# A change to a kernel

A Trainium2 kernel in raw Bass. Each change is traced through the code before it is run; then its result is given, and at the end why.

## The inputs

From the reference program:

~~~python
kernel_name = 'mk_perceiver_d1_seqx_r2_6ea839'
~~~

The reference program's inputs, by name, type and shape:

~~~text
x: float32 [1, 512, 512]
ctx_1024: float32 [1, 8192, 512]
L0_xattn_Wq: float32 [512, 512]
L0_xattn_Wk: float32 [512, 512]
L0_xattn_Wv: float32 [512, 512]
L0_xattn_gru_wi: float32 [1536, 512]
L0_xattn_gru_wh: float32 [1536, 512]
L0_xattn_gru_bi: float32 [1536]
L0_xattn_gru_bh: float32 [1536]
L0_xattn_slot_norm_w: float32 [512]
L0_xattn_input_norm_w: float32 [512]
L0_attn_w_qkv: float32 [1536, 512]
L0_attn_w_out: float32 [512, 512]
L0_attn_q_norm_w: float32 [32]
L0_attn_k_norm_w: float32 [32]
L0_ffn_proj_w: float32 [6, 512]
L0_ffn_anchors: float32 [6, 6]
L0_ffn_routing_temp: float32 []
L0_ffn_w1: float32 [6, 512, 256]
L0_ffn_w2: float32 [6, 256, 512]
~~~

## The kernel

This version passes the check below. Parts that the changes do not touch are left out, as marked.

~~~python
from contextlib import ExitStack
import numpy as np
import concourse.bass as bass
from concourse import mybir
F32 = mybir.dt.float32
F16 = mybir.dt.float16
BF16 = mybir.dt.bfloat16
ALU = mybir.AluOpType
ACT = mybir.ActivationFunctionType
AX = mybir.AxisListType
P = 128
D = 512
C = D // P
K = 512
TT = K // P
# ... lines 16 to 19 left out
ITERS = 3
H = 16
HD = D // H
HG = H // 4
# ... lines 24 to 29 left out
SCALE = float(D) ** -0.5
# ... lines 31 to 36 left out
QK_UNITS = C
# ... lines 38 to 54 left out
S_MAX = 2.0 ** 14
# ... lines 56 to 65 left out
def slot_kernel(nc, x, ctx, wq, wk, wv, wi_t, wh_u, win_b, small, half, wqkv_t, wout_t, w1_t, w2,
                proj_t, out):
    stack = ExitStack()
    with stack:
        def sb(name, shape, dt=F32):
            return stack.enter_context(nc.sbuf_tensor(name, shape, dt))
        def sem(name):
            return stack.enter_context(nc.semaphore(name))
        pt_dram = nc.dram_tensor("pt_scratch", (NT, P, 2 * C * P), F16, kind="Internal").ap()
        wu_dram = nc.dram_tensor("weight_units", (UNITS, P, 2 * C * P), F16, kind="Internal").ap()
        pn = sb("pn", [P, NT * 2 * D], F16)
        pt = sb("pt", [P, RING, 2, C, P], F16)
        cx = sb("cx", [P, RING, D])
        wr = sb("wr", [P, WRING, 2, C, P], F16)
        h32 = sb("h32", [P, C, K])
        hs = sb("hs", [P, 2, C, K], F16)
# ... lines 82 to 91 left out
        st = sb("st", [P, 128])
# ... lines 93 to 96 left out
        def pn_tile(t, part):
            return pn[:, bass.ds(t * (2 * D) + part * D, D)]
        def pn_w(t, part, c):
            return pn[:, bass.ds(t * (2 * D) + part * D + c * P, P)]
# ... lines 101 to 103 left out
        base = NT * D
        GU = C * P
# ... lines 106 to 113 left out
        wiT = take(C * 3 * D).rearrange("p (c e) -> p c e", c=C)
        wv_s = take(C * D).rearrange("p (c e) -> p c e", c=C)
        wq_s = take(C * D).rearrange("p (c e) -> p c e", c=C)
        wk_s = take(C * D).rearrange("p (c e) -> p c e", c=C)
        wqk = take(C * D).rearrange("p (c e) -> p c e", c=C)
        winb = take(D)
        x_s = take(TT * D).rearrange("p (t d) -> p t d", t=TT)
        assert base >= 4 * D
# ... lines 122 to 125 left out
        att_t = region(0, 4 * GU).bitcast(F16).rearrange("p (g i a t) -> p g i a t", g=HG, i=TT, a=2)
        att16 = region(4 * GU, 4 * GU).bitcast(F16).rearrange("p (g i a d) -> p g i a d", g=HG, i=TT, a=2)
        att32 = [region((8 + n) * GU, GU).rearrange("p (i d) -> p i d", i=TT) for n in range(2)]
        TAIL_W = TAIL_UNITS * GU
        vals = [region(TAIL_W + i * TT * D, TT * D).rearrange("p (t d) -> p t d", t=TT) for i in range(6)]
        x1, xn, xnT, q_n, k_n, v_n = vals
        assert TAIL_W + 6 * TT * D <= NT * D
# ... lines 133 to 135 left out
        ka = region(TAIL_W + 3 * TT * D, 2 * TT * D).bitcast(F16).rearrange("p (h t) -> p h t", t=K)
        hs_flat, qu_flat = (b[:, :, :, :].rearrange("p a c k -> p (a c k)") for b in (hs, qu))
        h32_flat = h32[:, :, :].rearrange("p c k -> p (c k)")
        ea_flat = ea[:, :, :].rearrange("p a k -> p (a k)")
        v_high = region(TAIL_W + 5 * TT * D, TT * H * VW // 2).bitcast(F16).rearrange("p (t h d) -> p t h d", t=TT, h=H)
        v_low16 = hs_flat[:, 0:TT * D].rearrange("p (t h d) -> p t h d", t=TT, h=H)
        e32 = (region(TAIL_W + 2 * TT * D, PCOLS), qu_flat.bitcast(F32)[:, 0:PCOLS])
# ... lines 143 to 145 left out
        qk3 = [ea_flat[:, n * 768:(n + 1) * 768].bitcast(F16).rearrange("p (h a d) -> p h a d", h=H, a=3) for n in range(2)]
        rope_t = wr[:, :, :, :, :].bitcast(F32).rearrange("p s a c k -> p (s a c k)")[:, 0:7 * D].rearrange("p (s d) -> p s d", s=7)
        banks = stack.enter_context(nc.psum_tensor("banks", [P, 8 * 512], F32))
        ps_all = banks[:, :]
        ps = [ps_all[:, i * 512:(i + 1) * 512] for i in range(8)]
# ... lines 151 to 159 left out
        vec = sem("vec_step")
# ... lines 161 to 197 left out
        x1_in = sem("x1_in")
        y_set, out_stored = sem("y_set"), sem("out_stored")
        back_turned, xn_set, xn_turned = (sem(n) for n in ("back_turned", "xn_set", "xn_turned"))
        PASSES = ((0, 3, 0), (3, 6, 1), (6, 9, 2), (9, 10, 3))
        def tail_src(k, g, j):
# ... lines 203 to 205 left out
            return w[j * P:(j + 1) * P, bass.ds((g - first) * D, D)] if k < 3 else w[j * P:(j + 1) * P, :]
        TAIL_SET = 6
# ... lines 208 to 212 left out
        s_mm, s_max, m_set, m_turned, m_kept = (
            sem(n) for n in ("s_mm", "s_max", "m_set", "m_turned", "m_kept"))
        st_mm, e_set, p_high, p_low_first, pv_mm, att_set, att_high, att_low = (
            sem(n) for n in ("st_mm", "e_set", "p_high", "p_low_first", "pv_mm", "att_set", "att_high", "att_low"))
        att_in = [sem(f"att_in{g}") for g in range(HG)]
# ... lines 218 to 221 left out
        qk3_high, qk3_low, qk_turned, qk_kept = (sem(n) for n in ("qk3_high", "qk3_low", "qk_turned", "qk_kept"))
        v_high_set, v_low_set, tail_set = (sem(n) for n in ("v_high_set", "v_low_set", "tail_set"))
        o_mm = sem("o_mm")
        z_mm, router_exps, l_sub, w_set, w_turned, wT_kept = (
            sem(n) for n in ("z_mm", "router_exps", "l_sub", "w_set", "w_turned", "wT_kept"))
        h_mm, h_act, wb_mm, hw_set, y_mm = (sem(n) for n in ("h_mm", "h_act", "wb_mm", "hw_set", "y_mm"))
        LEAD_T = 3
        LEAD_S = RING
        pickers_set = sem("pickers_set")
        xh_high, xh_low = sem("xh_high"), sem("xh_low")
# ... lines 232 to 237 stand in the diff
        slot_stats = diag[:, 0, 0:2 * TT * 6].rearrange("p (i k s) -> p i k s", i=TT, k=2)
        rb16 = rb[0:W3, 0:K // 2].bitcast(F16)
# ... lines 240 to 245 stand in the diff
        H_BANK = [(ps[4], ps[5], ps[1], ps[2])[q] if q < 4 else ps[4 + q % 2] for q in range(12)]
        O_BANK = (ps[4], ps[5], ps[6], ps[3])
        T_BANK = (ps[4:8], (ps[0], ps[1], ps[2], ps[7]))
        GELU = (ea[:, 0], ea[:, 1], qu_flat.bitcast(F32)[:, 0:K], qu_flat.bitcast(F32)[:, K:2 * K])
        S_BANK = ps[4:7]
        ST_BANK = ps[0:3]
        PV_BANK = (ps[3], ps[7])
        def qk_halves(n, half):
            i = n % TT
# ... lines 255 to 276 left out
        def _(sp):
# ... lines 278 to 285 left out
            for gt in range(3):
                if gt == 2:
                    sp.dma_start(x_s, x[0].rearrange("(t p) d -> p t d", p=P)).then_inc(x_in, 16)
                e = slice(gt * D, (gt + 1) * D)
# ... lines 290 to 293 left out
            def load_ctx(g, j):
                sp.dma_start(cx[:, j, :], ctx_v[:, bass.ds((g * RING + j) * D, D)]).then_inc(cx_in[j], 16)
# ... lines 296 to 309 left out
            def turn_tile(g, j):
# ... lines 311 to 315 left out
                sp.dma_start_transpose(pt[:, j].rearrange("p a c e -> p (a c) e"), pn[:, bass.ds((g * RING + j) * (2 * D), 2 * D)])                    .then_inc(pt_in[j], 16)
# ... lines 317 to 350 left out
            for w in range(2):
                sp.dma_start(aw[:, w * HD:(w + 1) * HD],
# ... lines 353 to 368 left out
            load_units(2, 0, QK_UNITS)
            sp.wait_ge(cx_sq, NT + TAIL_UNITS)
            tiles(sp, lambda g, j: load_pt(2, g, j), 0, 1)
            for first, last, k in PASSES:
                def load_split(g, j):
                    load_pt(2, g, j)
                    sp.wait_ge(part_low, NT + g * RING + j - (2 * RING - 1))
                    sp.dma_start(cx[:, j, :], tail_src(k, g - 1, j)).then_inc(cx_in[j], 16)
                tiles(sp, load_split, first + 1, last + 1)
            tiles(sp, lambda g, j: load_pt(2, g, j), PASSES[-1][1] + 1)
            load_units(2, QK_UNITS, UNITS)
            for g in range(HG):
                sp.wait_ge(att_low, g + 1)
                sp.dma_start_transpose(att_t[:, g].rearrange("p i a t -> p (i a) t"),
                                       att16[:, g].rearrange("p i a d -> p (i a d)")).then_inc(att_in[g], 16)
            for i in range(TT):
                sp.wait_ge(y_set, i + 1)
                sp.dma_start(out[0, i * P:(i + 1) * P, :], x1[:, i]).then_inc(out_stored, 16)
            sp.wait_ge(out_stored, 16 * TT)
        @block.gpsimd
        def _(pool):
            pool.memset(ones[:, :], 1.0).then_inc(ones_set, 1)
            pool.memset(st[:, 0:1], -0.5).then_inc(ones_set, 1)
            pool.memset(st[:, 1:2], EPS / S_X ** 2).then_inc(ones_set, 1)
            pool.memset(st[:, 2:3], EPS).then_inc(ones_set, 1)
            pool.memset(aw[:, 80:84], 0.0).then_inc(ones_set, 1)
# ... lines 395 to 401 left out
            def iteration(it, first):
# ... lines 403 to 406 left out
                def row_scale(g, j):
                    pool.wait_ge(cx_sq, g * RING + j + 1)
                    pool.tensor_tensor(st[:, 44 + j:45 + j], st[:, 40 + j:41 + j], st[:, 1:2], ALU.add).then_inc(cx_ms, 1)
# ... lines 410 to 423 left out
                if it == 1:
                    for first_g, last_g, k in PASSES:
                        def add_square(g, j):
# ... lines 427 to 429 left out
                            pool.tensor_tensor(aw[:, 80 + k:81 + k], aw[:, 80 + k:81 + k], aw[:, 84 + j:85 + j], ALU.add)\
# ... lines 431 to 433 left out
                    power(aw[:, 88:92], aw[:, 92:96], 4, pool_pow)
# ... lines 435 to 441 left out
            pool.dma_start(x1, x[0].rearrange("(t p) d -> p t d", p=P)).then_inc(x1_in, 16)
# ... lines 443 to 445 left out
            power(aw[:, 65:66], aw[:, 66:67], 1, aw_pow)
            pool.wait_ge(aw_pow, 1)
            for n in range(4):
                pool.memset(ka[96:P, 4 * n:4 * n + 4], S_MAX).then_inc(tail_set, 1)
            pool.wait_ge(tail_set, 4)
            pool.memset(v_high[:, :, :, HD:HD + 1], 1.0).then_inc(tail_set, 1)
            pool.memset(junk[:, :], 0.0).then_inc(tail_set, 1)
            pool.wait_ge(tail_set, TAIL_SET)
# ... lines 454 to 458 left out
            def head_add(n):
                pool.wait_ge(qk_raw, n + 1)
                rot = rope_t[:, n % 2]
                pool.tensor_tensor(rot, rot, rope_t[:, SWAP[n % 2]], ALU.add).then_inc(qk_rot, 1)
            def head_scale(n):
# ... lines 464 to 466 left out
                rot = rope_t[:, n % 2].rearrange("p (h d) -> p h d", h=H)
                pool.tensor_tensor(rot, rot, rope_t[:, 5, o + 32:o + 32 + H].unsqueeze(2).to_broadcast([P, H, HD]), ALU.mult)\
                    .then_inc(qk_set, 1)
            def head_low(n):
# ... lines 471 to 473 left out
                pool.tensor_tensor(qk3[n % 2][:, :, at], rope_t[:, n % 2].rearrange("p (h d) -> p h d", h=H),
                                   qk3[n % 2][:, :, 0], ALU.subtract).then_inc(qk3_low, 1)
            for n in range(2 * TT):
                if n == 0:
                    head_add(0)
                head_scale(n)
                if n + 1 < 2 * TT:
                    head_add(n + 1)
                head_low(n)
            def low_p(h):
                a, b = P_SPAN[1]
                pool.wait_ge(e_set, 2 * h + 2)
                pool.wait_ge(p_high, 2 * h + 2)
# ... lines 487 to 494 stand in the diff
            def split_high(dst, src, scale, done):
                act.activation(dst, src, ACT.Copy, scale=scale).then_inc(done, 1)
            def square_slots(c):
                act.activation(slot_squares[c], h32[:, c], ACT.Square).then_inc(slot_sq, 1)
            act.wait_ge(consts_in, 64)
            act.wait_ge(wqk_kept, C)
            act.activation(ea[:, :, :], wqk, ACT.Square, accum_out=st[:, 20:21]).then_inc(wqk_sq, 1)
            def put_slots():
                for c in range(C):
# ... lines 504 to 506 left out
                    split_high(hs[:, 0, c], h32[:, c], S_X, slots_high)
# ... lines 508 to 540 left out
            def iteration(it, first):
# ... lines 542 to 548 left out
                def square_unit(g, j):
# ... lines 550 to 552 left out
                    act.activation(junk[:, :], cx[:, j, :], ACT.Square, accum_out=aw[:, 84 + j:85 + j]).then_inc(cx_sq, 1)
                def unit_half(g, j):
# ... lines 555 to 557 left out
                    act.activation(pn_tile(n, 0), cx[:, j, :], ACT.Copy, scale=aw[:, 92 + k:93 + k]).then_inc(part_high, 1)
                def square(g, j):
                    act.wait_ge(cx_in[j], 16 * g + 16)
                    act.activation(junk[:, :], cx[:, j, :], ACT.Square, scale=D ** -0.5 / S_X, accum_out=st[:, 40 + j:41 + j]).then_inc(cx_sq, 1)
# ... lines 562 to 611 left out
                def high_slots(c):
                    split_high(hs[:, 0, c], h32[:, c], S_X, slots_high)
# ... lines 614 to 649 left out
            def head_high(n):
# ... lines 651 to 653 left out
                src = rope_t[:, n % 2].rearrange("p (h d) -> p h d", h=H).unsqueeze(2).to_broadcast([P, H, 2, HD])
                to = qk3[n % 2][:, :, 0:3:2] if n < TT else qk3[n % 2][:, :, 0:2]
                act.activation(to, src, ACT.Copy).then_inc(qk3_high, 1)
            def keep_qk(n):
                act.wait_ge(qk_turned, n + 1)
                act.activation(*qk_halves(n, 1), ACT.Copy).then_inc(qk_kept_up, 1)
            act.wait_ge(aw_step, 3)
            head_squares(0)
            for n in range(2 * TT):
                act.wait_ge(head_sum, n + 1)
                if n >= 2:
                    act.wait_ge(head_r, n - 1)
                o = (n % 2) * 64
                act.activation(rope_t[:, 5, o + 16:o + 16 + H], rope_t[:, 5, o:o + H], ACT.Sqrt, scale=1 / HD,
                               bias=st[:, 78:79]).then_inc(head_rms, 1)
                if n + 1 < 2 * TT:
                    head_squares(n + 1)
# ... lines 671 to 683 stand in the diff
                act.wait_ge(st_mm, 2 * h + g + 1)
                if h >= 2:
                    act.wait_ge((p_low_first, p_low_rest)[g], h - 1)
                act.activation(e32[h % 2][:, a:b], src, ACT.Exp, bias=aw[:, 68:69], scale=aw[:, 67:68]).then_inc(e_set, 1)
                if h >= 2:
                    act.wait_ge(pv_mm, h - 1)
                act.activation(p_hi[h % 2][:, a:b], src, ACT.Exp, bias=aw[:, 68:69], scale=aw[:, 67:68]).then_inc(p_high, 1)
            def att_halves(g):
                act.wait_ge(att_set, 4 * (g + 1))
                act.activation(att16[:, g, :, 0], att32[g % 2], ACT.Copy).then_inc(att_high, 1)
            for h in range(H):
# ... lines 695 to 698 left out
            att_halves(HG - 1)
# ... lines 700 to 728 left out
        def _(dve):
            count = [0]
            def step(ins):
                count[0] += 1
                ins.then_inc(vec, 1)
                dve.wait_ge(vec, count[0])
            def split_low(dst, src, scale, high, done):
                dve.scalar_tensor_tensor(dst, src, scale, high, ALU.mult, ALU.subtract).then_inc(done, 1)
            def post(ins):
                count[0] += 1
                ins.then_inc(vec, 1)
            def layer_norm(src, dst, done):
                for i in range(TT):
                    post(dve.bn_stats(st[:, 96 + 6 * i:102 + 6 * i], src[:, i]))
                dve.wait_ge(vec, count[0])
                for i in range(TT):
                    post(dve.bn_aggr(st[:, 120 + 2 * i:122 + 2 * i], st[:, 96 + 6 * i:102 + 6 * i]))
                dve.wait_ge(vec, count[0])
                dve.tensor_scalar(st[:, 8:12], st[:, 121:128:2], LN_EPS, None, ALU.add).then_inc(ln_stats, 1)
                dve.wait_ge(pool_pow, 1)
                for i in range(TT):
                    dve.tensor_scalar(dst[:, i], src[:, i], st[:, 120 + 2 * i:121 + 2 * i], st[:, 12 + i:13 + i],
                                      ALU.subtract, ALU.mult).then_inc(done, 1)
            def layer_norm_by_tile(src, dst, powers, done, tile_stats, follow):
                def norm(i):
                    dve.wait_ge(pool_pow, powers + i + 1)
                    dve.tensor_scalar(dst[:, i], src[:, i], st[:, 120 + 2 * i:121 + 2 * i], st[:, 12 + i:13 + i],
                                      ALU.subtract, ALU.mult).then_inc(done, 1)
                for i in range(TT):
                    tile_stats(i)
                    dve.tensor_scalar(st[:, 8 + i:9 + i], st[:, 121 + 2 * i:122 + 2 * i], LN_EPS, None, ALU.add)\
# ... lines 760 to 775 left out
            step(dve.tensor_tensor(gb[:, 0:8], sm[:, BI:BI + 8], sm[:, BH:BH + 8], ALU.add))
            step(dve.tensor_scalar(gb[:, 0:8], gb[:, 0:8], 0.5, None, ALU.mult))
            step(dve.tensor_scalar(gb[:, 8:12], sm[:, BH + 8:BH + 12], 0.5, None, ALU.mult))
            for c in range(C):
                dve.wait_ge(slots_high, c + 1)
                split_low(hs[:, 1, c], h32[:, c], S_X, hs[:, 0, c], slots_low)
            dve.wait_ge(norm_sum, 1)
            dve.tensor_scalar(st[:, 16:17], ps[0][:, 0:1], S_W ** -2, TINY, ALU.mult, ALU.add).then_inc(norm_in, 1)
# ... lines 784 to 791 left out
            def add_squares(b):
                sq = slot_squares
                dve.wait_ge(slot_sq, (C - 1) * (b + 1))
                dve.tensor_tensor(sq[0], sq[0], sq[1], ALU.add).then_inc(slot_sq_sum, 1)
                dve.wait_ge(slot_sq_sum, 4 * b + 1)
                dve.tensor_tensor(sq[0], sq[0], sq[2], ALU.add).then_inc(slot_sq_sum, 1)
            def add_last_square(b):
# ... lines 799 to 801 left out
                dve.tensor_tensor(sq[0], sq[0], sq[C - 1], ALU.add).then_inc(slot_sq_sum, 1)
# ... lines 803 to 818 left out
            def tail_tables():
                dve.wait_ge(consts_in, 96)
                dve.tensor_tensor(aw[:, 0:HD], aw[:, 0:HD], aw[:, HD:2 * HD], ALU.mult).then_inc(aw_step, 1)
                dve.wait_ge(aw_step, 1)
                step(dve.tensor_tensor(aw[:, HD:2 * HD], aw[:, 0:HD], aw[:, 0:HD], ALU.mult))
                step(dve.reduce_sum(aw[:, 64:65], aw[:, HD:2 * HD], AX.X))
                dve.tensor_scalar(aw[:, 65:66], aw[:, 64:65], S_QK ** -2, TINY, ALU.mult, ALU.add).then_inc(aw_step, 1)
                cos_t = sm[:, COS:COS + TT * HD].rearrange("p (t d) -> p t d", t=TT)
                sin_t = sm[:, SIN:SIN + TT * HD].rearrange("p (t d) -> p t d", t=TT)
                post(dve.tensor_scalar(tab[:, 2], cos_t, S_QK, None, ALU.mult))
                post(dve.tensor_scalar(tab[:, 3], sin_t, S_QK, None, ALU.mult))
                dve.wait_ge(aw_pow, 1)
                step(dve.tensor_scalar(aw[:, 0:HD], aw[:, 0:HD], aw[:, 66:67], None, ALU.mult))
                w_row = aw[:, 0:HD].unsqueeze(1).to_broadcast([P, TT, HD])
                post(dve.tensor_tensor(tab[:, 0], cos_t, w_row, ALU.mult))
                post(dve.tensor_tensor(tab[:, 1], sin_t, w_row, ALU.mult))
                post(dve.memset(aw[:, 68:69], S_P_LN))
                step(dve.reciprocal(aw[:, 69:70], aw[:, 66:67]))
                dve.tensor_scalar(aw[:, 67:68], aw[:, 69:70], ATT_SCALE / S_QK, None, ALU.mult).then_inc(vec, 1)
                count[0] += 1
                step(dve.reciprocal(aw[:, 72:76], aw[:, 92:96]))
                step(dve.tensor_scalar(st[:, 76:77], aw[:, 92:93], S_X, None, ALU.mult))
                step(dve.reciprocal(st[:, 77:78], st[:, 76:77]))
                step(dve.tensor_scalar(aw[:, 70:71], st[:, 77:78], aw[:, 75:76], 1 / S_V, ALU.mult, ALU.mult))
                step(dve.tensor_scalar(st[:, 4:5], aw[:, 73:74], 1 / S_X, None, ALU.mult))
                step(dve.tensor_scalar(st[:, 5:6], aw[:, 93:94], 1 / (32 * S_R), None, ALU.mult))
                step(dve.tensor_scalar(st[:, 6:7], aw[:, 73:74], aw[:, 74:75], 32.0, ALU.mult, ALU.mult))
                dve.tensor_scalar(st[:, 78:79], st[:, 76:77], st[:, 76:77], EPS, ALU.mult, ALU.mult).then_inc(aw_step, 1)
            def iteration(it, first):
                final = it == ITERS - 1
# ... lines 849 to 861 left out
                dve.tensor_scalar(st[:, 32:36], RED[:, 0:TT], 1 / D, EPS, ALU.mult, ALU.add).then_inc(sum_in, 1)
# ... lines 863 to 866 left out
                def query_low(f):
                    dve.wait_ge(move_high, 2 * C * it + f + 1)
                    dve.tensor_tensor(qu[:, 1, f], ea[:, f], qu[:, 0, f], ALU.subtract).then_inc(move_low, 1)
                if first:
                    dve.wait_ge(norm_sum, 2)
                    dve.tensor_scalar(st[:, 17:18], ps[3][:, 0:1], S_W ** -2, TINY, ALU.mult, ALU.add).then_inc(norm_in, 1)
# ... lines 873 to 887 left out
                def weights(g, j):
# ... lines 889 to 894 left out
                    dve.scalar_tensor_tensor(ah[:, b, 1], ea[:, b], st[:, 92 + b:93 + b], ah[:, b, 0], ALU.mult, ALU.subtract)\
                        .then_inc(attn_low, 1)
                    dve.wait_ge(acc_done, T + it + 2)
                    dve.scalar_tensor_tensor(acc[:, :], ea[:, b], st[:, 92 + b:93 + b], acc[:, :], ALU.mult, ALU.add)\
# ... lines 899 to 921 left out
                else:
                    def unit_low(g, j):
                        n = (g - 1) * RING + j
                        dve.wait_ge(part_high, NT + n + 1)
                        split_low(pn_tile(n, 1), cx[:, j], aw[:, 92 + k:93 + k], pn_tile(n, 0), part_low)
# ... lines 927 to 930 left out
                    if it == 1:
                        tiles(dve, plain, 0, NG - 1)
                        for j in range(RING):
                            plain(NG - 1, j)
                            if j == 1:
                                dve.wait_ge(norm_sum, 3)
                                dve.tensor_scalar(aw[:, 88:92], ps[6][:, 0:4], S_W ** -2, TINY, ALU.mult, ALU.add)\
# ... lines 938 to 945 left out
                dve.tensor_scalar(st[:, 32:36], RED[:, 0:TT], EPS * S_A, None, ALU.add).then_inc(gate_step, 1)
# ... lines 947 to 950 left out
                def update_low(c):
                    dve.wait_ge(move_high, 2 * C * it + C + c + 1)
                    dve.tensor_tensor(qu[:, 1, c], ea[:, c], qu[:, 0, c], ALU.subtract).then_inc(move_low, 1)
                for c in range(C):
                    dve.tensor_tensor(ea[:, c], U[c][:, :], rb[:, :], ALU.mult).then_inc(move_kept, 1)
                    if c >= 1:
                        update_low(c - 1)
                update_low(C - 1)
                if final:
                    tail_tables()
                def low_slots(c):
                    dve.wait_ge(slots_high, C * (it + 1) + c + 1)
                    split_low(hs[:, 1, c], h32[:, c], S_X, hs[:, 0, c], slots_low)
                for a in range(C):
# ... lines 965 to 970 stand in the diff
                    dve.wait_ge(gate_step, GATE_STEPS * it + 4 * a + 3)
                    dve.scalar_tensor_tensor(ea[:, 2], ea[:, 0], 1.0, ea[:, 2], ALU.add, ALU.mult).then_inc(gate_step, 1)
                    dve.wait_ge(gate_step, GATE_STEPS * it + 4 * a + 4)
# ... lines 974 to 987 stand in the diff
                        low_slots(2)
                        add_squares(it + 1)
                    dve.wait_ge(tanh_n, n + 1)
                    dve.tensor_tensor(ea[:, 2], h32[:, a], ea[:, 3], ALU.subtract).then_inc(gate_step, 1)
                    dve.wait_ge(gate_step, GATE_STEPS * it + 4 * a + 5)
                    dve.wait_ge(tanh_z, n + 1)
                    dve.scalar_tensor_tensor(ea[:, 2], ea[:, 1], 1.0, ea[:, 2], ALU.add, ALU.mult).then_inc(gate_step, 1)
                    dve.wait_ge(gate_step, GATE_STEPS * it + 4 * a + 6)
                    dve.scalar_tensor_tensor(h32[:, a], ea[:, 2], 0.5, ea[:, 3], ALU.mult, ALU.add).then_inc(h_new, 1)
                if not final:
# ... lines 998 to 1001 left out
            def slot_tile_stats(i):
                dve.wait_ge(back_turned, TT + i + 1)
                step(dve.tensor_tensor(x1[:, i, D - P:D], x1[:, i, D - P:D], ps[4 + i][:, D - P:D], ALU.add))
                step(dve.bn_stats(slot_stats[:, i, 1], x1[:, i, D - P:D]))
                step(dve.bn_aggr(st[:, 120 + 2 * i:122 + 2 * i], slot_stats[:, i]))
# ... lines 1007 to 1010 left out
            layer_norm_by_tile(x1, xn, 4, xn_set, slot_tile_stats, lambda i: low_x(0, i))
            def rotate(n):
                i, w = n % TT, n // TT
                src = ps[n % 4][:, :]
                cos = tab[:, 2 * w, i].unsqueeze(1).to_broadcast([P, H, HD])
                sn = tab[:, 2 * w + 1, i].rearrange("p (s d) -> p s d", s=2)
                sh = src.rearrange("p (h s d) -> p h s d", h=H, s=2)
                sw = rope_t[:, SWAP[n % 2]].rearrange("p (h s d) -> p h s d", h=H, s=2)
# ... lines 1019 to 1021 left out
                dve.tensor_tensor(rot.rearrange("p (h d) -> p h d", h=H), src.rearrange("p (h d) -> p h d", h=H),
                                  cos, ALU.mult)
                for s in range(2):
                    ins = dve.tensor_tensor(sw[:, :, s], sh[:, :, 1 - s], sn[:, s].unsqueeze(1).to_broadcast([P, H, HD // 2]),
                                            ALU.mult)
                ins.then_inc(qk_raw, 1)
            def head_norm(n):
                dve.wait_ge(rope_sq, n + 1)
                dve.reduce_sum(rope_t[:, 5, (n % 2) * 64:(n % 2) * 64 + H],
                               rope_t[:, 3 + n % 2].rearrange("p (h d) -> p h d", h=H), AX.X).then_inc(head_sum, 1)
            def keep_qk(n):
                dve.wait_ge(qk_turned, n + 1)
                dve.tensor_copy(*qk_halves(n, 0)).then_inc(qk_kept, 1)
            def low_v(i):
                dve.wait_ge(v_high_set, i + 1)
                dve.scalar_tensor_tensor(v_low16[:, i], ps[i][:, :].rearrange("p (h d) -> p h d", h=H), S_V,
                                         v_high[:, i, :, 0:HD], ALU.mult, ALU.subtract).then_inc(v_low_set, 1)
            for n in range(2 * TT):
                head_norm(n)
                rotate(n)
                if n >= 3:
                    keep_qk(n - 3)
# ... lines 1044 to 1063 stand in the diff
            def low_p(h):
                a, b = P_SPAN[0]
                dve.wait_ge(e_set, 2 * h + 1)
                dve.wait_ge(p_high, 2 * h + 1)
                if h >= 2:
                    dve.wait_ge(pv_mm, h - 1)
                dve.tensor_tensor(p_lo[h % 2][:, a:b], e32[h % 2][:, a:b], p_hi[h % 2][:, a:b], ALU.subtract).then_inc(p_low_first, 1)
            def normal(pair):
                src = PV_BANK[pair % 2][:, 0:8 * VW].rearrange("p (h i d) -> p h i d", h=2, i=TT)
                r = aw[:, 104 + 8 * (pair % 2):112 + 8 * (pair % 2)]
                dve.wait_ge(pv_mm, 2 * pair + 2)
                step(dve.reciprocal(r.rearrange("p (h i) -> p h i", h=2), src[:, :, :, HD]))
                for k in range(2):
                    at = (2 * (pair % 2) + k) * HD
                    dve.tensor_tensor(att32[pair // 2 % 2][:, :, at:at + HD], src[:, k, :, 0:HD],
                                      r[:, 4 * k:4 * k + 4].unsqueeze(2).to_broadcast([P, TT, HD]), ALU.mult).then_inc(att_set, 1)
# ... lines 1080 to 1094 stand in the diff
                low_p(h)
# ... lines 1096 to 1108 stand in the diff
                dve.wait_ge(o_mm, i + 1)
                step(dve.scalar_tensor_tensor(x1[:, i], O_BANK[i][:, :], aw[:, 70:71], x1[:, i], ALU.mult, ALU.add))
                step(dve.bn_stats(st[:, 96 + 6 * i:102 + 6 * i], x1[:, i]))
                step(dve.bn_aggr(st[:, 120 + 2 * i:122 + 2 * i], st[:, 96 + 6 * i:102 + 6 * i]))
            layer_norm_by_tile(x1, xn, 8, xn_set, attention_tile_stats, lambda i: low_x(1, i))
            step(dve.reduce_sum(st[0:W3, 32:32 + NE], ident[0:W3, 0:W3].rearrange("p (k e) -> p e k", e=NE), AX.X))
            dve.tensor_copy(pick, st[0:W3, 32:32 + NE].unsqueeze(2).to_broadcast([W3, NE, P])).then_inc(pickers_set, 1)
            q_r = rope_t[:, 0, 0:TT * NE].rearrange("p (t d) -> p t d", t=TT)
            prod = rope_t[:, 1, 0:TT * NE * NE].rearrange("p (t e d) -> p t e d", t=TT, e=NE)
            logit = rope_t[:, 2, 0:TT * NE]
# ... lines 1119 to 1133 left out
            step(dve.tensor_scalar(logit, logit, -6.0, st[:, 54:55], ALU.add, ALU.mult))
# ... lines 1135 to 1138 left out
            step(dve.tensor_tensor(gt_, gt_, eq_, ALU.add))
# ... lines 1140 to 1142 left out
            dve.tensor_tensor(shifted.rearrange("p (t e) -> p t e", t=TT), lg, top.unsqueeze(2).to_broadcast([P, TT, NE]),
                              ALU.subtract).then_inc(l_sub, 1)
# ... lines 1145 to 1152 left out
            step(dve.tensor_tensor(w_rest, wt, w3[:, :, 0:NE], ALU.subtract))
            step(dve.tensor_copy(w3[:, :, NE:2 * NE], w_rest))
            dve.tensor_tensor(w3[:, :, 2 * NE:W3], w_rest, w3[:, :, NE:2 * NE], ALU.subtract).then_inc(w_set, 1)
# ... lines 1156 to 1165 left out
            for q in range(12):
# ... lines 1167 to 1169 left out
                dve.tensor_tensor(hwh[:, 1, q], HW32[(q + 1) % 2], hwh[:, 0, q], ALU.subtract).then_inc(hw_low, 1)
            for i in range(TT):
                dve.wait_ge(y_mm, i + 1)
                dve.scalar_tensor_tensor(x1[:, i], ps[i][:, :], st[:, 6:7], x1[:, i], ALU.mult, ALU.add).then_inc(y_set, 1)
        @block.tensor
        def _(pe):
# ... lines 1176 to 1179 left out
            def busy(n, bank):
                for _ in range(n):
                    mm(bank[:, :], zeros16, tail_w[:, W2, 0])
# ... lines 1183 to 1192 left out
            def gate_product(n):
# ... lines 1194 to 1196 left out
                for k in range(C):
                    ins = mm(ps[4 + n % 4][:, :], wv_s[:, k, c * P:(c + 1) * P], wiT[:, k, gt * D:(gt + 1) * D], k == 0, k == C - 1)
# ... lines 1199 to 1217 left out
            def iteration(it, first):
                def unit_part(u, bank, move, starts, stops, chunks=range(C), ready=None):
                    if 0 in chunks:
                        pe.wait_ge(unit_in[u % WRING], it * (16 * (UNITS // WRING)) + 16 * (u // WRING + 1))
                    for c in chunks:
                        if ready is not None:
                            ready(c)
                        for pi, (a, b) in enumerate(PARTS3):
                            ins = mm(bank[:, :], wr[:, u % WRING, a, c, :], move[:, b, c, :],
                                     starts and c == 0 and pi == 0, stops and c == C - 1 and pi == 2)
                    if C - 1 in chunks:
                        ins.then_inc(unit_used, 1)
# ... lines 1230 to 1239 left out
                if first:
                    for f in range(C):
# ... lines 1242 to 1245 left out
                        unit_part(f, QB[f], hs, True, True, range(C), slots_ready if f == 0 else None)
# ... lines 1247 to 1254 left out
                else:
                    pe.wait_ge(h_new, C * it - 1)
                    for f in range(C):
# ... lines 1258 to 1261 left out
                        unit_part(f, QB[f], hs, True, False, range(C - 1), slots_ready if f == 0 else None)
                    slots_ready(C - 1)
                    for f in range(C):
                        if f == 2:
                            broadcast(0)
                        unit_part(f, QB[f], hs, False, True, range(C - 1, C))
# ... lines 1268 to 1304 left out
                if it == 1:
                    pe.wait_ge(cx_ms, NT + TAIL_UNITS)
                    mm(ps[6][:, 0:4], ones[:, :], aw[:, 80:84]).then_inc(norm_sum, 1)
                for j in range(RING):
                    if j == RING - 1:
                        if it == 1:
                            pe.wait_ge(norm_in, 3)
                        unit_part(QK_UNITS, GB(0)[0], hs, True, False)
# ... lines 1313 to 1320 left out
                for a in range(C):
                    B = GB(a)
                    u0 = QK_UNITS + 6 * a
                    n = C * it + a
                    if a >= 2:
                        pe.wait_ge(h_new, n - 1)
                    if a > 0:
                        unit_part(u0, B[0], hs, True, False)
                    else:
                        pe.wait_ge(exped, (it + 1) * NT)
                    unit_part(u0 + 1, B[1], hs, True, False, range(C // 2))
# ... lines 1332 to 1344 stand in the diff
                    unit_part(u0 + 4, B[3], qu, True, True)
                    unit_part(u0 + 5, B[1], qu, False, True)
            iterations(pe, iteration)
            pe.wait_ge(h_new, C * ITERS)
            for i in range(TT):
                turn(ps[4 + i][:, (C - 1) * P:D], h32[:, C - 1, i * P:(i + 1) * P]).then_inc(back_turned, 1)
            def turn_xn(n, i):
                pe.wait_ge(xn_set, TT * n + i + 1)
                for c in range(C):
# ... lines 1354 to 1366 left out
                if C - 1 in chunks:
                    ins.then_inc(qkv_mm, 1)
            def turn_qk(n):
                pe.wait_ge(qk3_high, n + 1)
                pe.wait_ge(qk3_low, n + 1)
                if n >= 2:
                    pe.wait_ge(qk_kept, n - 1)
                    pe.wait_ge(qk_kept_up, n - 1)
                for h in range(H):
# ... lines 1376 to 1382 stand in the diff
            qkv(0)
            turn_xn(0, 2)
            turn_xn(0, 3)
            for n in range(1, 3 * TT - 1):
                qkv(n)
                if n >= 3:
                    turn_qk(n - 3)
            qkv(3 * TT - 1, range(C // 2))
            pe.wait_ge(qk_kept, 2 * TT)
# ... lines 1392 to 1394 left out
            pe.wait_ge(tail_set, TAIL_SET)
            def s_product(h, k):
# ... lines 1397 to 1399 left out
                if h >= 1:
                    pe.wait_ge(s_max, 4 * (h - 1) + (1, 3, 3, 4)[k])
# ... lines 1402 to 1406 left out
            def turn_m(h):
                pe.wait_ge(m_set, h + 1)
                for i in range(TT):
                    ins = pe.transpose(S_BANK[2][96:P, :].bitcast(F16)[:, K + i * P:K + (i + 1) * P], qm[:, h % 4, i], ident16,
                                       tile_position=(0, 96))
                ins.then_inc(m_turned, 1)
            def st_product(h):
                pe.wait_ge(m_kept, h + 1)
                for g, blocks in enumerate(P_BLOCKS):
                    if h >= 1:
                        pe.wait_ge(p_high, 2 * (h - 1) + g + 1)
                    for b in blocks:
                        o = ps_all[:, P_AT[b]:P_AT[b] + K - b * P]
                        mm(o, ka[:, h, b * P:(b + 1) * P], qa_rows(h, slice(0, P))[:, b * P:K], True, False, skip_group_check=True)
# ... lines 1421 to 1426 stand in the diff
                if pair >= 2 and h % 2 == 0:
                    pe.wait_ge(att_set, 2 * (pair - 1))
                for i in range(TT):
                    o = PV_BANK[pair % 2][:, ((h % 2) * TT + i) * VW:((h % 2) * TT + i) * VW + HD + 1]
                    for b in range(i + 1):
                        at = P_AT[b] + (i - b) * P
                        hi, lo = p_hi[h % 2][:, at:at + P], p_lo[h % 2][:, at:at + P]
                        mm(o, hi, v_high[:, b, h, 0:HD + 1], b == 0, False, skip_group_check=True)
                        mm(o[:, 0:HD], hi, v_low16[:, b, h], False, False, skip_group_check=True)
# ... lines 1436 to 1440 left out
            turn_m(0)
            for k in range(4):
                s_product(1, k)
            def attention_out(g):
                pe.wait_ge(att_in[g], 16)
                for i in range(TT):
                    for pi, (a, b) in enumerate(PARTS3):
                        ins = mm(O_BANK[i][:, :], att_t[:, g, i, a], tail_w[:, WOUT + g, b], g == 0 and pi == 0,
                                 g == HG - 1 and pi == 2, skip_group_check=True)
                    if g == HG - 1:
# ... lines 1451 to 1464 stand in the diff
                    s_product(h + 2, 3)
            pe.wait_ge(att_set, H - 2)
            attention_out(0)
            pv(H - 1)
            for g in range(1, HG):
                attention_out(g)
            def router(i):
                pe.wait_ge(x32_set, i + 1)
                for c in range(C):
# ... lines 1474 to 1483 stand in the diff
                for c in range(C):
                    for pi, (a, b) in enumerate(PARTS3):
                        ins = mm(H_BANK[q][:, :], tail_w[:, W1 + 4 * (q // 4) + c, a, (q % 4) * P:(q % 4 + 1) * P], xh[1][:, b, c, :],
                                 c == 0 and pi == 0, c == C - 1 and pi == 2)
                ins.then_inc(h_mm, 1)
            def weight_rows(e):
                if e >= 2:
                    pe.wait_ge(hw_set, 2 * (e - 1))
                mm(ps[6 + e % 2][:, :], pick[:, e], rb16).then_inc(wb_mm, 1)
            def expert_out(q):
                pe.wait_ge(hw_low, q + 1)
                for i in range(TT):
                    for pi, (a, b) in enumerate(PARTS3):
                        ins = mm(ps[i][:, :], hwh[:, b, q, i * P:(i + 1) * P], tail_w[:, W2 + q, a], q == 0 and pi == 0,
                                 q == 11 and pi == 2)
                    if q == 11:
# ... lines 1500 to 1505 stand in the diff
            pe.wait_ge(w_set, 1)
            for i in range(TT):
                ins = pe.transpose(ps[6][0:W3, :].bitcast(F16)[:, i * P:(i + 1) * P], w3[:, i], ident16)
            ins.then_inc(w_turned, 1)
            hidden(3)
            pe.wait_ge(wT_kept, 1)
            pe.wait_ge(pickers_set, 2)
            weight_rows(0)
            weight_rows(1)
# ... lines 1515 to 1524 left out
def layouts(x, ctx_1024, L0_xattn_Wq, L0_xattn_Wk, L0_xattn_Wv, L0_xattn_gru_wi, L0_xattn_gru_wh,
# ... lines 1526 to 1542 left out
        rows(L0_ffn_anchors), lower, cos, sin, np.eye(P, dtype=np.float32)], axis=1)
    wh_u = f(L0_xattn_gru_wh).reshape(3, C, P, C, P).transpose(4, 1, 0, 3, 2)
    return {
# ... lines 1546 to 1549 left out
        "w1_t": f(L0_ffn_w1).transpose(1, 0, 2).reshape(D, NE * DE), "w2": f(L0_ffn_w2).reshape(NE * DE, D),
        "proj_t": f(L0_ffn_proj_w).reshape(NE, C, P).transpose(2, 1, 0).reshape(P, C * NE),
    }
def kernel(**inputs):
# ... lines 1554 to 1562 left out
    args.append(nc.dram_tensor("out_0", (1, K, D), F32, kind="ExternalOutput").ap())
# ... lines 1564 to 1566 left out
~~~

## The check

Each version is built for the chip and then run in the instruction-level simulator with its race detector on. The run must end, and the outputs must be finite and agree with the reference within bounds. A version can fail by a data race, a semaphore race, a deadlock, NaN or inf, wrong values, a read of memory that it has not written, or a refusal by the build. The simulator fills memory that was never written with NaN and refuses most reads of bytes that still belong to an earlier tile.

## Change 1, to the kernel above

~~~diff
--- before.py
+++ after.py
@@ -232,6 +232,7 @@
         x32_set, hw_high, hw_low = sem("x32_set"), sem("hw_high"), sem("hw_low")
         head_sum = sem("head_sum")
         mask_set = sem("mask_set")
+        m_step = sem("m_step")
         junk = sb("junk", [P, D], F16)
         aw = sb("aw", [P, 128])
         qm = junk[:, :].rearrange("p (s i d) -> p s i d", s=4, i=TT)
@@ -240,6 +241,7 @@
         w3 = acc[:, 0:TT * W3 // 2].bitcast(F16).rearrange("p (t e) -> p t e", t=TT)
         tab = rb[:, :].rearrange("p (w t d) -> p w t d", w=4, t=TT)
         gb = sb("gb", [P, 3 * C])
+        qm32 = st[:, 32:40].rearrange("p (s i) -> p s i", s=2)
         qk_rot = sem("qk_rot")
         def GB(a):
             return (ps[6], ps[4], ps[5], ps[7]) if a % 2 == 0 else ps[0:4]
@@ -487,8 +489,25 @@
                 if h >= 2:
                     pool.wait_ge(pv_mm, h - 1)
                 pool.tensor_tensor(p_lo[h % 2][:, a:b], e32[h % 2][:, a:b], p_hi[h % 2][:, a:b], ALU.subtract).then_inc(p_low_rest, 1)
+            def set_m(h):
+                nm = aw[:, 96 + 4 * (h % 2):100 + 4 * (h % 2)]
+                pool.wait_ge(s_max, 4 * h + 4)
+                pool.tensor_scalar(qm32[:, h % 2], nm, 1 / S_MAX, None, ALU.mult).then_inc(m_step, 1)
+                pool.wait_ge(m_step, 2 * h + 1)
+                pool.tensor_copy(qm[:, h % 4, :, 0], qm32[:, h % 2]).then_inc(m_step, 1)
+                pool.wait_ge(m_step, 2 * h + 2)
+                pool.tensor_tensor(qm[:, h % 4, :, 1], qm32[:, h % 2], qm[:, h % 4, :, 0], ALU.subtract).then_inc(m_set, 1)
+            def att_rest(g):
+                pool.wait_ge(att_high, g + 1)
+                pool.tensor_tensor(att16[:, g, :, 1], att32[g % 2], att16[:, g, :, 0], ALU.subtract).then_inc(att_low, 1)
+            set_m(0)
+            set_m(1)
             for h in range(H):
+                if h + 2 < H:
+                    set_m(h + 2)
                 low_p(h)
+                if h >= 7 and h % 4 == 3:
+                    att_rest((h - 7) // 4)
             row_powers(1 + TT)
         @block.scalar
         def _(act):
@@ -671,13 +690,15 @@
                 if n >= 3:
                     keep_qk(n - 3)
                 head_high(n)
-            for n in range(2 * TT - 3, 2 * TT):
-                keep_qk(n)
-            act.wait_ge(tail_set, TAIL_SET)
-            for i in range(TT):
+            def high_v(i):
                 act.wait_ge(qkv_mm, 2 * TT + i + 1)
                 act.activation(v_high[:, i, :, 0:HD], ps[i][:, :].rearrange("p (h d) -> p h d", h=H), ACT.Copy,
                                scale=S_V).then_inc(v_high_set, 1)
+            act.wait_ge(tail_set, TAIL_SET)
+            for n in range(2 * TT - 3, 2 * TT):
+                high_v(n - 2 * TT + 3)
+                keep_qk(n)
+            high_v(TT - 1)
             def exps(h, g):
                 a, b = P_SPAN[g]
                 src = ps_all[:, a:b]
@@ -965,6 +986,14 @@
                     n = C * it + a
                     A = GB(a)
                     unit = it * UNITS + QK_UNITS + 6 * a
+                    if a == C - 1 and final:
+                        dve.wait_ge(x1_in, 16)
+                        for i in range(TT):
+                            dve.wait_ge(back_turned, i + 1)
+                            post(dve.tensor_tensor(x1[:, i, 0:D - P], x1[:, i, 0:D - P], ps[4 + i][:, 0:D - P], ALU.add))
+                        dve.wait_ge(vec, count[0])
+                        for i in range(TT):
+                            post(dve.bn_stats(slot_stats[:, i, 0], x1[:, i, 0:D - P]))
                     dve.wait_ge(unit_used, unit + 3)
                     dve.wait_ge(tanh_r, n + 1)
                     dve.tensor_scalar(ea[:, 2], A[2][:, :], st[:, 27:28], gb[:, 8 + a:9 + a], ALU.mult, ALU.add).then_inc(gate_step, 1)
@@ -974,14 +1003,6 @@
                     if a == C - 1 and not final:
                         low_slots(0)
                         low_slots(1)
-                    if a == C - 1 and final:
-                        dve.wait_ge(x1_in, 16)
-                        for i in range(TT):
-                            dve.wait_ge(back_turned, i + 1)
-                            post(dve.tensor_tensor(x1[:, i, 0:D - P], x1[:, i, 0:D - P], ps[4 + i][:, 0:D - P], ALU.add))
-                        dve.wait_ge(vec, count[0])
-                        for i in range(TT):
-                            post(dve.bn_stats(slot_stats[:, i, 0], x1[:, i, 0:D - P]))
                     dve.wait_ge(unit_used, unit + 5)
                     dve.scalar_tensor_tensor(ea[:, 2], A[3][:, :], st[:, 29:30], ea[:, 2], ALU.mult, ALU.add).then_inc(n_in_set, 1)
                     if a == C - 1 and not final:
@@ -1044,20 +1065,18 @@
                 o = (n % 2) * 64
                 dve.wait_ge(head_rms, n + 1)
                 dve.reciprocal(rope_t[:, 5, o + 32:o + 32 + H], rope_t[:, 5, o + 16:o + 16 + H]).then_inc(head_r, 1)
+            dve.wait_ge(tail_set, TAIL_SET)
             for n in range(2 * TT - 3, 2 * TT):
+                low_v(n - 2 * TT + 3)
                 keep_qk(n)
             def s_maximum(h, k):
                 i = S_ROWS[k]
                 b, at = S_AT[i]
                 dve.wait_ge(s_mm, 4 * h + (1, 3, 3, 4)[k])
+                if h >= 2:
+                    dve.wait_ge(m_set, h - 1)
                 dve.tensor_reduce(aw[:, 96 + 4 * (h % 2) + i:97 + 4 * (h % 2) + i], S_BANK[b][:, at:at + (i + 1) * P], AX.X,
                                   ALU.max, negate=True).then_inc(s_max, 1)
-            def set_m(h):
-                nm = aw[:, 96 + 4 * (h % 2):100 + 4 * (h % 2)]
-                dve.wait_ge(s_max, 4 * h + 4)
-                step(dve.tensor_scalar(qm[:, h % 4, :, 0], nm, 1 / S_MAX, None, ALU.mult))
-                dve.scalar_tensor_tensor(qm[:, h % 4, :, 1], nm, 1 / S_MAX, qm[:, h % 4, :, 0], ALU.mult, ALU.subtract)\
-                    .then_inc(m_set, 1)
             def keep_m(h):
                 dve.wait_ge(m_turned, h + 1)
                 dve.tensor_copy(qa_rows(h, slice(96, P)), S_BANK[2][96:P, :].bitcast(F16)[:, K:2 * K]).then_inc(m_kept, 1)
@@ -1080,15 +1099,12 @@
             def att_rest(g):
                 dve.wait_ge(att_high, g + 1)
                 dve.tensor_tensor(att16[:, g, :, 1], att32[g % 2], att16[:, g, :, 0], ALU.subtract).then_inc(att_low, 1)
-            dve.wait_ge(tail_set, TAIL_SET)
             for h in range(2):
                 for k in range(4):
                     s_maximum(h, k)
-                set_m(h)
-                for i in range(2 * h, 2 * h + 2):
-                    low_v(i)
                 if h == 0:
                     keep_m(0)
+            low_v(TT - 1)
             for h in range(H):
                 if h + 1 < H:
                     keep_m(h + 1)
@@ -1096,13 +1112,10 @@
                 if h + 2 < H:
                     for k in range(4):
                         s_maximum(h + 2, k)
-                    set_m(h + 2)
                 if 3 <= h < H - 1 and h % 2 == 1:
                     normal((h - 3) // 2)
                 if h == H - 2:
                     normal(H // 2 - 2)
-                if h >= 7 and h % 4 == 3:
-                    att_rest((h - 7) // 4)
             normal(H // 2 - 1)
             att_rest(HG - 1)
             def attention_tile_stats(i):
@@ -1332,13 +1345,13 @@
                     if a == 0:
                         broadcast(1)
                     unit_part(u0 + 1, B[1], hs, True, False, range(C // 2, C))
-                    unit_part(u0 + 2, B[2], hs, True, True)
                     if it == ITERS - 1 and a == C - 1:
                         pe.wait_ge(h_new, C * ITERS - 1)
                         for i in range(TT):
                             for c in range(C - 1):
                                 ins = turn(ps[4 + i][:, c * P:(c + 1) * P], h32[:, c, i * P:(i + 1) * P])
                             ins.then_inc(back_turned, 1)
+                    unit_part(u0 + 2, B[2], hs, True, True)
                     unit_part(u0 + 3, B[0], qu, False, True, ready=updates_ready if a == 0 else None)
                     if a == 0:
                         pe.wait_ge(bc_kept, 2 * it + 2)
@@ -1376,7 +1389,7 @@
                     bank = ps[4 + 2 * (n % 2) + h // 8][0:96, :].bitcast(F16)
                     ins = pe.transpose(bank[:, (h % 8) * P:(h % 8 + 1) * P], qk3[n % 2][:, h].rearrange("p a d -> p (a d)"), ident16)
                 ins.then_inc(qk_turned, 1)
-            busy(12, ps[0])
+            busy(8, ps[0])
             turn_xn(0, 0)
             busy(3, ps[0])
             turn_xn(0, 1)
@@ -1421,6 +1434,9 @@
                         ins = mm(o[:, 0:P], maskb, identb, False, True, skip_group_check=True)
                     ins.then_inc(st_mm, 1)
             def pv(h):
+                if h == 0:
+                    pe.wait_ge(v_high_set, TT)
+                    pe.wait_ge(v_low_set, TT)
                 pe.wait_ge(p_low_first, h + 1)
                 pe.wait_ge(p_low_rest, h + 1)
                 pair = h // 2
@@ -1451,14 +1467,14 @@
                         ins.then_inc(o_mm, 1)
             for h in range(H):
                 if h == 0:
-                    pe.wait_ge(v_high_set, TT)
-                    pe.wait_ge(v_low_set, TT)
+                    pe.wait_ge(v_high_set, TT - 1)
+                    pe.wait_ge(v_low_set, TT - 1)
                 st_product(h)
-                if h + 1 < H:
-                    turn_m(h + 1)
                 if h + 2 < H:
                     for k in range(3):
                         s_product(h + 2, k)
+                if h + 1 < H:
+                    turn_m(h + 1)
                 if h >= 1:
                     pv(h - 1)
                 if h + 2 < H:
@@ -1474,10 +1490,10 @@
                     ins = mm(ps[6][:, i * NE:(i + 1) * NE], xnT[:, c, i * P:(i + 1) * P], pj[:, c * NE:(c + 1) * NE], c == 0, c == C - 1)
                 ins.then_inc(z_mm, 1)
             for i in range(TT):
-                busy((3, 5, 2, 2)[i], ps[7])
+                busy((3, 5, 5, 2)[i], ps[7])
                 turn_xn(1, i)
-                if i >= 1:
-                    router(i - 1)
+                if i >= 2:
+                    router(i - 2)
             def hidden(q):
                 if q >= 4:
                     pe.wait_ge(h_act, (q - 3) if q < 6 else q - 1)
@@ -1500,6 +1516,7 @@
                         ins.then_inc(y_mm, 1)
             pe.wait_ge(xh_low, 2 * TT)
             hidden(0)
+            router(TT - 2)
             router(TT - 1)
             hidden(1)
             hidden(2)
~~~

### Trace

1. Hunks in order.
 - New semaphore `m_step`; new name `qm32 = st[:, 32:40]`, viewed as two slots of four fp32.
 - Pool gains `set_m` (s_max, m_step, m_set, qm, aw[96:104]) and `att_rest(0..2)` (att_high, att_low, att16, att32).
 - ACT interleaves `high_v(0..2)` with `keep_qk(5..7)`; `high_v(3)` comes last (ps[0..3], v_high_set).
 - DVE moves the x1 addition and `bn_stats` ahead of the a=3 gate steps (x1_in, back_turned, ps[4..7]).
 - DVE moves `low_v(0..2)` up, adds `wait_ge(m_set, h - 1)` to `s_maximum`, drops `set_m`, and keeps only `att_rest(HG - 1)`.
 - PE moves the slot turns before `unit_part(u0 + 2)`, changes busy counts, puts the v waits for TT in `pv(0)` and TT - 1 before `st_product(0)`, moves `turn_m(h + 1)` after three `s_product`s, and delays the routers.

2. `m_step` arithmetic. `set_m(0)` increments to 1, waits for 1, increments to 2, waits for 2. `set_m(9)` begins at 18 and waits for 19 and 20. `set_m(15)` ends at 32. Only Pool increments and waits. Each dependent Pool instruction has its wait, so the same-engine reads are covered. Operands are all SBUF, fp32 or fp16, which is legal for Pool.

3. Can `set_m(2)` overwrite qm32 slot 0 while `set_m(0)` reads it? It waits for s_max 12. `s_maximum(2, k)` waits for `m_set` 1, the completion of the last read by `set_m(0)`. For h=15, m_set 14 covers `set_m(13)`. The same wait protects aw[96:104], which `s_maximum(h)` rewrites.

4. Slot qm[h % 4]: does `set_m(4)` on Pool overwrite what `turn_m(0)` reads? s_max 20 follows, on DVE, `keep_m(3)`, which waited for m_turned 4. For h=15, `keep_m(14)` comes first. Closed. The later use of st[0:W3, 32:32+NE] follows o_mm, which follows all of `turn_m` and hence m_set 16.

5. Attention loop for deadlock. At PE trip h=0: `st_product(0)` needs m_kept 1 (`keep_m(0)`, in DVE's prelude); `s_product(2, 0..2)` need s_max 5 and 7, given by the prelude; `turn_m(1)` needs m_set 2 (Pool's prelude). DVE trip 0: `keep_m(1)` needs m_turned 2, available without any later DVE work. Middle trip h=7: `turn_m(8)` needs m_set 9, which Pool makes in trip 6 before `low_p(6)`; its s_max 36 is from DVE trip 6. `pv(6)` needs Pool's `low_p(6)`. Last trip h=15: only `st_product(15)` and `pv(14)` remain. No cycle in the printed lines. The extra waits inside `s_product` (lines 1397 to 1406) are left out.

6. `turn_m` writes ps[6], partitions 96 to 127. Its earlier reader `keep_m(h)` is closed by m_kept in `st_product(h)`; the maximum over that bank is closed by m_set. S_AT is left out, so which `s_product` uses ps[6] is not shown.

7. The v hunks. `high_v(0)` needs qkv_mm 9. PE issues qkv(8), turn_qk(5), qkv(9), turn_qk(6), qkv(10), turn_qk(7); turn_qk(7) needs qk_kept 6 and qk_kept_up 6, given by `keep_qk(5)` after `high_v(0)` and `low_v(0)`. No cycle. `st_product(0)` writes below ps[3] with v counts 3, so ps[0..2] have been read; `pv(0)` writes ps[3] after counts of 4. `low_v(0)` now writes hs while qkv(9..11) may run; whether xh[0] lies in hs is in left-out lines, so nothing is concluded from it.

8. Gate hunk. The turns wait for h_new 11, so the a=2 gates have been read out of ps[4..7]. The a=3 gates use ps[0:4]. DVE waits for back_turned, which now needs only h_new 11 and earlier PE work. The adds are followed by `dve.wait_ge(vec, count[0])` before `bn_stats`. The x1 load's guards (lines 435 to 441) are left out. The routers keep their order 0, 1, 2, 3 into ps[6], and `hidden(0)` uses ps[4].

9. att32 reuse. DVE no longer waits for att_high before normal(4) overwrites att32[0] at h=11. normal(4) waits for pv_mm 10; pv(9) waits for p_low_rest 10; Pool's `low_p(9)` is after `att_rest(0)` (trip 7), which waited for att_high 1. The Trainium skill says the Pool queue is strict FIFO, each core finishing its share of one instruction before the next, so the read is finished too. normal(6) against `att_rest(1)`: `low_p(13)` follows trip 11. Closed.

10. att_low itself. SP does `sp.wait_ge(att_low, g + 1)` for g = 0..3. Increments 1 to 3 should be Pool's, from trips 7, 11 and 15. The last is DVE's `att_rest(HG - 1)`. Before the change one engine made all four in program order. Question: is DVE's increment ordered after Pool's third?
 - DVE's instruction waits for att_high 4. That comes from ACT `att_halves(3)`, which waits for att_set 16, given by normal(7), which waits for pv_mm 16.
 - pv(15) waits for `p_low_rest` 16, which is Pool's `low_p(15)`.
 - In Pool's trip 15, `low_p(h)` is issued first and `att_rest(2)` after it. The chain therefore reaches back only to a point before `att_rest(2)`.
 - `attention_out(0)` precedes pv(15), but needs only att_in[0], hence att_low 1. Nothing in that chain needs att_low 3.
 - ACT's order gives att_high 3 before att_high 4, but att_high 3 is only the input of `att_rest(2)`, not its completion.

11. Consequence. With Pool late in trip 15, att_low stands at 2, DVE's instruction raises it to 3, and `wait_ge(att_low, 3)` passes. SP then transposes att16[:, 2], whose low half Pool has not written. Two different increments can meet that wait. On ordinary timing Pool probably finishes first, because DVE still awaits pv(15), normal(7) and ACT, but no semaphore enforces it. The pairs `p_low_first`/`p_low_rest` and `qk_kept`/`qk_kept_up` keep one engine per semaphore; att_low now breaks that pattern. For g = 0 and 1 the question closes: `low_p(15)` follows `att_rest(1)`.

12. Weighing. The moved `set_m`, att32 reuse, gate order and PE order close, except where lines are left out. The unordered fourth increment of att_low against the wait for 3 is a property of the dependency graph and holds on every schedule. The data race on att16[:, 2] follows from the same gap. The forecast is a semaphore race on att_low; the main uncertainty is the early `low_v` write into hs, which could show as a data race earlier.

Verdict before the run: it fails with a semaphore race (chance of passing: 12 in 100).

### Result

The version failed with a semaphore race.

~~~text
SemaphoreRace: DVE (I-5300) increments semaphore 210:att_low from 3 to 4 and is not ordered after SP (I-1206)'s wait for it >= 3, which can be met by Pool (I-1662) (incremented it to 3) and also by this update: on hardware the wait may pass after either.
~~~

## Trying a fix

Steps 10 and 11 found this: DVE I-5300 is att_rest(HG - 1), raising att_low from 3 to 4; Pool I-1662, att_rest(2), raised it to 3; SP I-1206 waits for 3. DVE must follow Pool's third increment, which a wait for 3 on DVE supplies.

~~~diff
--- before.py
+++ after.py
@@ -1099,4 +1099,5 @@
             def att_rest(g):
                 dve.wait_ge(att_high, g + 1)
+                dve.wait_ge(att_low, g)
                 dve.tensor_tensor(att16[:, g, :, 1], att32[g % 2], att16[:, g, :, 0], ALU.subtract).then_inc(att_low, 1)
             for h in range(2):
~~~

The only DVE call has g = 3, so its increment now follows all three increments that SP's wait for 3 counts; the final total stays 4. No cycle arises: Pool's att_rest(2) needs att_high 3, which rests on att_set 12, and nothing from DVE's last att_rest. What remains is a hidden fault in the later part, where the routers moved, or around a left-out line. The late position of I-5300 weighs towards a pass. Chance of passing: 86 in 100.

The patched version passed the check.

The pass confirms that `dve.wait_ge(att_low, g)` closes the order at `att_low` in the simulator; the patched version was not run on a chip. The patch cures the fault. It gives up only the overlap of DVE's last `att_rest` with Pool's `att_rest(2)`, and the division of work between the engines stays. The moved hunks passed together; none was tested alone.

## Why change 1 failed

The deciding rule is that of a wait for at least a count: an increment that the wait does not count, but that can meet it in place of one that it counts, must be ordered either after the wait or after the increments that it counts. The run's message applies it by naming both updates that can meet SP's wait. Before the change DVE issued all four `att_rest` calls in order, so each later increment followed the counted ones. A chip could be harmed too by the failing version, since its code leaves the order open, though usual timing probably hides it.

The trace in hindsight. The forecast of the failing run was right. Steps 10 and 11 decided it and hold: the first found where the chain behind DVE's increment ends, the second the wait that it leaves exposed.

Step 6 (`S_AT`), step 5 (waits inside `s_product`), step 7 (where `xh[0]` lies) and step 8 (guards of the x1 load) rested on left-out lines. The patched version keeps those parts of the change, so its pass settles them for the simulator, including the doubt about `low_v` writing `hs`; it settles nothing about a chip. The race on `att16[:, 2]` that steps 11 and 12 name has the same cause and is gone in the patched version.

To carry over. When part of a loop's work moves to another engine but both engines still increment one counting semaphore, trace for each wait whether the increment that it does not count is ordered after the wait or after the increments that it counts; if not, add the missing wait before that increment or give it its own semaphore.
